# A change to a kernel

A Trainium2 kernel in raw Bass. Each change is traced through the code before it is run; then its result is given, and at the end why.

## The inputs

From the reference program:

~~~python
kernel_name = 'mk_adj_preln_d4_adj_256_5be0ea'
~~~

The reference program's inputs, by name, type and shape:

~~~text
x: float32 [4096, 256]
adj: int32 [4096, 4096]
L0_gnn_W: float32 [256, 256]
L0_gnn_a: float32 [4, 128]
L1_gnn_W: float32 [256, 256]
L1_gnn_a: float32 [512, 1]
L2_gnn_weights: float32 [4, 256, 64]
L2_gnn_biases: float32 [4, 64]
L2_gnn_phis: float32 [4, 128, 1]
L3_gnn_Wq: float32 [256, 256]
L3_gnn_bq: float32 [256]
L3_gnn_Wk: float32 [256, 256]
L3_gnn_bk: float32 [256]
L3_gnn_Wv: float32 [256, 256]
L3_gnn_bv: float32 [256]
~~~

## The kernel

This version passes the check below. Parts that the changes do not touch are left out, as marked.

~~~python
import concourse.bass as bass
from concourse import mybir
from contextlib import ExitStack
F32 = mybir.dt.float32
BF16 = mybir.dt.bfloat16
FP8 = mybir.dt.float8e4
I32 = mybir.dt.int32
I16 = mybir.dt.int16
ALU = mybir.AluOpType
ACT = mybir.ActivationFunctionType
AX = mybir.AxisListType.X
P = 128
N = 4096
D = 256
T = N // P
SLOTS = 24
KT = 10
EC = KT * P
FW = 1296
# ... lines 20 to 38 left out
def wide(ap, axis, n):
    a = ap.unsqueeze(axis)
    shape = list(a.shape)
    shape[axis] = n
    return a.to_broadcast(shape)
class Steps:
    def __init__(self, sem):
        self.sem, self.n = sem, 0
# ... lines 47 to 73 left out
class Dense:
    def __init__(self, nc, ctx, own, io):
        self.io = io
        sem = lambda n: ctx.enter_context(nc.semaphore("g_" + n))
        self.load, self.store, self.made = sem("load"), sem("store"), sem("made")
        self.w_load, self.v_load = sem("w_load"), sem("v_load")
        self.vec, self.act, self.mat = sem("vec"), sem("act"), sem("mat")
        sb = lambda n, s, d=F32: own.enter_context(nc.sbuf_tensor("d_" + n, s, d))
        dr = lambda n, s: nc.dram_tensor("d_" + n, s, F32).ap()
# ... lines 83 to 143 left out
    def scalar(self, e):
        io, st, c16 = self.io, self.st, self.c16
# ... lines 146 to 150 left out
        for L in LAYERS:
# ... lines 152 to 154 left out
            nv, _, ns = self.project_steps(L)
# ... lines 156 to 177 left out
            av, _, aa, al = self.attend_steps(L)
            hv, hp = self.head_steps(L)
            with e.Fori(0, T) as i:
                rows = bass.ds(i * P, P)
                if L.n == 3:
                    go(self.adj[:].rearrange("p (t n) -> p t n", t=T),
                       io["adj"].rearrange("(t p) n -> p t n", p=P)[:, :, rows]).then_inc(self.load, 16)
                    go(self.qT[:], self.qd[:, :, rows]).then_inc(self.load, 16)
                else:
                    go(self.adj[:], io["adj"][rows, :]).then_inc(self.load, 16)
# ... lines 188 to 209 left out
    def vector(self, e):
# ... lines 211 to 214 left out
        for L in LAYERS:
            H, hd = L.heads, L.hd
            if L.n < 3:
                e.wait_ge(self.w_load, 16 * sum(LOADS[0:L.n + 1]))
                e.wait_ge(self.made, 5)
                for s in (1, 0):
                    dst = D + (H if s == 0 else 0)
                    e.wait_ge(self.vec, v0)
                    e.tensor_tensor(c16[:, 0:2 * D].rearrange("p (k n) -> p k n", k=2), wx[:, :, 0:D],
                                    wide(ab[:, s, :], 1, 2), ALU.mult).then_inc(self.vec)
# ... lines 225 to 229 left out
                    if L.n == 2:
                        e.wait_ge(self.vec, v0)
                        e.tensor_tensor(c16[0:1, 0:D], bx[0:1, 0:D], ab[0:1, s, :], ALU.mult).then_inc(self.vec)
# ... lines 233 to 236 left out
            nv, np, _ = self.project_steps(L)
            with e.Fori(0, T) as i:
# ... lines 239 to 249 left out
                e.tensor_scalar(h[:], x[:], st[:, 6:7], st[:, 10:11], ALU.subtract, ALU.mult).then_inc(self.vec)
# ... lines 251 to 268 left out
            with e.Fori(0, T) as i:
                done = lambda n: e.wait_ge(self.vec, i * av + n)
                e.wait_ge(self.load, i * (16 * al) + 16 * (ld + first + self.head_loads(L)))
                if L.n == 3:
                    e.tensor_copy(c16[:], self.adj[:]).then_inc(self.vec)
                    for g in range(8):
                        e.wait_ge(self.mat, i * ap + (p0 + g + 1))
                        e.tensor_scalar(mk[:, 512 * g:512 * g + 512], ps[3 + g % 2][:], -1.0, 10000.0, ALU.add,
                                        ALU.mult).then_inc(self.vec)
                else:
# ... lines 279 to 284 left out
                    e.tensor_scalar(mk[:], mk[:], -1.0, L.big, ALU.add, ALU.mult).then_inc(self.vec)
                v = v0 + self.mask_steps(L)
                p = p0 + (8 if L.n == 3 else 0)
                for hh in range(H):
                    done(v)
                    if L.n == 3:
                        for g in range(8):
                            e.wait_ge(self.mat, i * ap + (p + g + 1))
                            e.scalar_tensor_tensor(c16[:, 512 * g:512 * g + 512], ps[5 + g % 2][:], 0.125,
                                                   mk[:, 512 * g:512 * g + 512], ALU.mult, ALU.add).then_inc(self.vec)
                        v, p = v + 8, p + 8
                    else:
# ... lines 297 to 299 left out
                        e.scalar_tensor_tensor(c16[:], c16[:], L.slope, c16[:], ALU.mult, ALU.max).then_inc(self.vec)
# ... lines 301 to 306 left out
                    e.tensor_scalar(st[:, 1:2], st[:, 0:1], -1.0, None, ALU.mult).then_inc(self.vec)
# ... lines 308 to 315 left out
                    e.tensor_scalar(y[:, hd * hh:hd * hh + hd], ps[2][:, 0:hd], st[:, 3:4], None,
                                    ALU.mult).then_inc(self.vec)
# ... lines 318 to 332 left out
    def tensor(self, e):
# ... lines 334 to 337 left out
        for L in LAYERS:
# ... lines 339 to 341 left out
            nv, np, _ = self.project_steps(L)
# ... lines 343 to 401 left out
class Sparse:
    def __init__(self, nc, ctx, io, ps):
        self.io, self.ps = io, ps
        sem = lambda n: ctx.enter_context(nc.semaphore("s_" + n))
        two = lambda n: [sem(n + "0"), sem(n + "1")]
        self.v = sem("v")
        self.vs = Steps(self.v)
        self.made, self.copied = sem("made"), sem("copied")
        self.adj_in, self.x_in = [sem(f"adj{n}") for n in range(4)], [sem(f"x{n}") for n in range(8)]
        self.w_in, self.w_ok, self.bs_in, self.bs_ok = sem("w_in"), sem("w_ok"), sem("bs_in"), sem("bs_ok")
        self.gw_in, self.squared, self.normsq, self.rooted_w = sem("gw_in"), sem("sq"), sem("nsq"), sem("rw")
        self.shifted_w, self.conv, self.keyed = sem("sw"), sem("conv"), sem("keyed")
        self.piled, self.worded, self.found = sem("piled"), sem("worded"), sem("found")
        self.lists, self.lists_out, self.ruled, self.offset = sem("lists"), sem("lists_out"), sem("ruled"), sem("off")
        self.voted, self.votes, self.flagged, self.flag = sem("voted"), sem("votes"), sem("flagged"), sem("flag")
        self.iotas, self.begun, self.signed, self.spanned = sem("iotas"), sem("begun"), sem("signed"), sem("spanned")
        self.split, self.rowed, self.taken, self.listed = sem("split"), sem("rowed"), sem("taken"), sem("listed")
        self.rel_t, self.irt_ok, self.seg_ok, self.seg_in = sem("rel_t"), sem("irt"), sem("seg_ok"), sem("seg_in")
        self.var_ok, self.rooted, self.normed = sem("var"), sem("rooted"), sem("normed")
        self.hidden, self.turned, self.hT_ok = sem("hidden"), sem("turned"), sem("hT")
        self.projected, self.tabbed, self.tab_out, self.si_ok = sem("proj"), sem("tabbed"), two("tab"), sem("si")
        self.q_proj, self.q0_ok, self.r_ok, self.q1_ok = sem("q_proj"), sem("q0"), sem("r"), sem("q1")
        self.q2_ok, self.q_st, self.q_in, self.q_exp, self.q_mul = sem("q2"), sem("q_st"), two("q_in"), sem("qe"), sem("qm")
        self.gat, self.d0_in = [sem(f"gat{n}") for n in range(8)], two("d0")
        self.expanded, self.raw_ok, self.dotted = sem("expanded"), sem("raw"), sem("dotted")
        self.turned_raw, self.shifted, self.back, self.p_ok = sem("traw"), sem("shifted"), sem("back"), sem("p")
# ... lines 428 to 441 stand in the diff
        self.xs = sb("xs", [P, T, D])
        self.ST = sb("ST", [P, T, EC], FP8)
        ji = sb("ji", [P, T * SLOTS])
        self.lst = ji[:].rearrange("p (t s) -> p t s", t=T)
        self.irel, self.idx = (ji[:, T * KT * n:T * KT * (n + 1)].rearrange("p (t k) -> p t k", t=T) for n in range(2))
# ... lines 447 to 460 left out
        with ExitStack() as tables:
# ... lines 462 to 482 left out
            with ExitStack() as own:
# ... lines 484 to 488 left out
                u = s2("u", [P, 2 * EC + T * 26 + 40 * 24 + 16])
                self.iotaE = u[:, 0:EC]
# ... lines 491 to 498 stand in the diff
            self.S = s2("S", [P, 4, 4, P])
            self.F = s2("F", [16, HE])
            self.d0 = s2("d0", [16, 2, HW], BF16)
            self.pw = s2("pw", [P, 2, 20])
# ... lines 503 to 506 left out
    def bank(self, b, a=0, n=512):
        return self.ps[:, 512 * b + a:512 * b + a + n]
    def rows(self, L, t, n=1):
# ... lines 510 to 522 left out
    def out_bank(self, L, t):
        w = 260 if L.n == 3 else D + L.heads
        o = self.bank(4 + t % 2, 0, w)
# ... lines 526 to 531 stand in the diff
    def sp_dma(self, e, out, src, sem):
        e.dma_start(out, src, allow_slow_non_contiguous=True).then_inc(sem, 16)
    def sp_weights(self, e, L):
        ab = self.tmp[:, 0, :].rearrange("p (s n) -> p s n", s=2)
        for out, src in weight_loads(L, self.io, self.wx, self.bx, ab):
            self.sp_dma(e, out, src, self.w_in)
    def sp_look(self, e):
        io = self.io
        x = io["x"].rearrange("(t p) d -> p t d", p=P)
        self.sp_dma(e, self.xs[:, 0:4, :], x[:, 0:4, :], self.x_in[0])
        self.sp_weights(e, LAYERS[0])
        for q in range(32):
            if q % 4 == 2 and q < 30:
                g = q // 4 + 1
                self.sp_dma(e, self.xs[:, 4 * g:4 * g + 4, :], x[:, 4 * g:4 * g + 4, :], self.x_in[g])
# ... lines 547 to 549 left out
            self.sp_dma(e, self.adj[:, r], io["adj"].rearrange("(b p) n -> p b n", p=P)[
                :, 8 * r:8 * r + 8, 512 * s:512 * s + 512], self.adj_in[r])
            if q == 4:
                for j, n in enumerate("qk"):
                    a = GW + D * j
                    self.sp_dma(e, self.wx[:, :, a:a + D], io["W" + n].rearrange("(k p) n -> p k n", p=P), self.gw_in)
                    self.sp_dma(e, self.bx[0:1, a:a + D], io["b" + n].unsqueeze(0), self.gw_in)
        e.wait_ge(self.lists, 1)
        self.sp_dma(e, self.tab_d[0].rearrange("(t p) d -> p t d", p=P)[:, :, D + 4:D + 4 + SLOTS // 2],
                    self.lst16.rearrange("p (t s) -> p t s", t=T), self.lists_out)
        e.wait_ge(self.flagged, 1)
        self.sp_dma(e, self.flag_d, self.flag_i(), self.flag)
    def flag_i(self):
        return self.flag_t[0:1, :]
    def sp_edges(self, e):
        e.wait_ge(self.seg_ok, 1)
        self.sp_dma(e, self.seg_d, self.segb, self.seg_in)
        e.wait_ge(self.seg_in, 16)
    def sp_d0(self, e, L, n):
# ... lines 569 to 571 left out
        for half in range(2):
            self.sp_dma(e, self.d0[half * 2 * H:(half + 1) * 2 * H, b, :],
                        wide(self.seg_d[2 * n:2 * n + 2, 512 * half:512 * half + HW], 1, H), self.d0_in[b])
    def sp_q_load(self, e, t):
        e.wait_ge(self.q_st, 16 * 16 if t < 2 else 16 * (t // 2 + 1))
        if t >= 2:
            e.wait_ge(self.q_exp, 5 * (t - 1))
        self.sp_dma(e, self.qs[:, t % 2, :], self.q_d[P * t:P * t + P, :], self.q_in[t % 2])
# ... lines 580 to 601 stand in the diff
            if L.n < 3:
                e.wait_ge(self.projected, T * (L.n + 1))
                self.sp_weights(e, LAYERS[L.n + 1])
            if L.n == 1:
                e.wait_ge(self.sym_ok, 1)
                self.sp_dma(e, self.sym_d, self.sym_i(), self.sym)
            if L.n == 2:
                e.wait_ge(self.bs_ok, 1)
                self.sp_dma(e, self.bs[1:2, :], self.bias_part(1), self.bs_in)
                e.wait_ge(self.bs_ok, 2)
                self.sp_dma(e, self.bs[2:3, :], self.bias_part(2), self.bs_in)
# ... lines 613 to 646 stand in the diff
        e.wait_ge(self.made, 1)
        e.affine_select(out=ident[:], in_=ident[:], compare_op=ALU.not_equal, fill=1.0, base=0, pattern=[[-1, P]],
                        channel_multiplier=1).then_inc(self.made)
# ... lines 650 to 667 left out
    def gp_edges(self, e):
        e.iota(self.iotaE, [[1, EC]], base=0, channel_multiplier=0,
# ... lines 670 to 678 left out
    def gp_gather(self, e, L, t):
# ... lines 680 to 684 left out
        if t >= L.ring:
            e.wait_ge(self.agg, 3 * (T * L.n + t - L.ring + 1))
# ... lines 687 to 701 left out
    def act_look(self, e):
        e.wait_ge(self.made, 3)
        e.activation(self.onesb[:], self.ones[0:3, :], ACT.Copy).then_inc(self.copied)
        e.activation(self.identb[:], self.ident[:], ACT.Copy).then_inc(self.copied)
        e.wait_ge(self.shifted_w, 1)
        e.activation(self.bits[:, 0:8], self.bits_i[:].bitcast(F32), ACT.Copy).then_inc(self.copied)
        e.activation(self.bits[:, 8:9], self.ones[:, 0:1], ACT.Copy).then_inc(self.copied)
        e.wait_ge(self.made, 8)
        e.activation(self.wrow[:], self.wrow_f[:].rearrange("p r w -> p (r w)"), ACT.Copy).then_inc(self.copied)
        for q in range(32):
# ... lines 712 to 715 left out
            e.activation(self.a8[:, q % 2], self.adj[:, r], ACT.Copy, saturate=False).then_inc(self.conv)
# ... lines 717 to 729 left out
            if q == 19:
# ... lines 731 to 734 left out
                e.activation(w[0:1, 0, :], self.bank(5)[0:1, :], ACT.Sqrt, scale=256.0).then_inc(self.rooted_w)
# ... lines 736 to 738 left out
    def act_keys(self, e, s):
# ... lines 740 to 743 left out
        e.activation(self.keys[:, s % 2].rearrange("p j (r w) -> p j r w", w=8), words[:, :, :, 0:8],
                     ACT.Copy).then_inc(self.keyed)
        e.activation(self.piles[:, s % 2], words[:, :, :, 8], ACT.Copy).then_inc(self.keyed)
    def act_hidden4(self, e, m):
# ... lines 748 to 750 left out
        for j in range(2):
            t = 2 * m + j
            e.activation(self.hb[:, j, :], self.xs[:, t, :], ACT.Relu, bias=st[:, 44 + t % 4:45 + t % 4],
                         scale=st[:, 40 + t % 4:41 + t % 4]).then_inc(self.hidden)
# ... lines 755 to 766 left out
    def act_hidden(self, e, l, m):
# ... lines 768 to 775 left out
        for j in range(2):
            t = 2 * m + j
            h = self.tbt[:, t % 4, 0:D] if l == 1 else self.hb[:, j, :]
            e.activation(h, self.xs[:, t, :], ACT.Relu, bias=st[:, 22 + j:23 + j],
                         scale=st[:, 20 + j:21 + j]).then_inc(self.hidden)
    def act_turned(self, e, l, m):
# ... lines 782 to 785 left out
        e.activation(self.hT[:].rearrange("p j k m -> p (j k m)"), self.bank(6), ACT.Copy).then_inc(self.hT_ok)
    def act_rows(self, e, l, m):
        L = LAYERS[l]
        H = L.heads
        cols = D + 2 * H
        if l == 3:
            for j in range(2):
# ... lines 793 to 796 left out
                e.activation(kv, self.bank(7), ACT.Copy).then_inc(self.tabbed)
# ... lines 798 to 804 left out
        for j in range(2):
            t = 2 * m + j
            e.wait_ge(self.projected, T * l + t + 1)
            if l == 1:
                e.activation(self.hw(m)[:, j, :], self.bank(7, 0, D), ACT.Copy)
                e.activation(self.tbt[:, t % 4, D:cols], self.bank(7, D, 2 * H), ACT.Copy).then_inc(self.tabbed)
            else:
                e.activation(self.tbt[:, t % 4, 0:cols], self.bank(7, 0, cols), ACT.Copy).then_inc(self.tabbed)
# ... lines 813 to 816 left out
    def act_q0(self, e, m):
        e.wait_ge(self.q_proj, 2 * m + 2)
        e.wait_ge(self.q_st, 16 * m)
        e.activation(self.qs[:, :, 0:D], self.bank(0).rearrange("p (j d) -> p j d", j=2), ACT.Copy,
                     scale=0.125).then_inc(self.q0_ok)
    def hw(self, m):
        return self.tmp[:, 1 + m % 2, :].rearrange("p (j d) -> p j d", j=2)
# ... lines 824 to 846 stand in the diff
    def act_double(self, e, n):
        raw = self.sc[:].rearrange("p (k n) -> p k n", k=KT)
        twice = self.sc2[:].rearrange("p (k s n) -> p k s n", k=HC, s=2)
        e.wait_ge(self.dotted, 10 * (n + 1))
        for s in range(2):
            m = e.activation(twice[:, :, s, :], raw[:, 4 * s:4 * s + HC, :], ACT.Copy)
        m.then_inc(self.raw_ok)
    def act_exp(self, e, L, n):
        H, G = L.heads, 16 * L.n + n
        pt = self.bank(2, 0, HC * 4 * H).rearrange("p (k s t h) -> p k s t h", k=HC, s=2, t=2)
# ... lines 857 to 862 stand in the diff
        to = self.p_bank(L)
        if n:
            e.wait_ge(self.weighed, 96 * max(L.n - 1, 0) + 6 * n)
        e.activation(to[:, 0:5], pt[:, 0:5, 0], ACT.Exp)
        e.activation(to[:, 5:10], pt[:, 1:6, 1], ACT.Exp).then_inc(self.p_ok)
# ... lines 868 to 876 left out
        m.then_inc(self.p_ok)
    def act_layer(self, e, L, lo, hi):
        l = L.n + 1
        if lo == 0:
            if L.n == 3:
                self.act_double(e, 0)
# ... lines 883 to 902 stand in the diff
                self.act_exp(e, L, n + 1)
            if L.n == 0:
# ... lines 905 to 927 left out
    def vec_weights(self, e, L):
# ... lines 929 to 944 left out
        for s in (1, 0):
            dst = D + (H if s == 0 else 0)
            e.tensor_tensor(prod, wx[:, :, 0:D], wide(ab[:, s, :], 1, 2), ALU.mult).then_inc(self.v)
# ... lines 948 to 951 left out
            if L.n == 2:
                e.tensor_tensor(prod[0:1, 0, :], bx[0:1, 0:D], ab[0:1, s, :], ALU.mult).then_inc(self.v)
# ... lines 954 to 957 left out
        e.nop().then_inc(self.w_ok)
    def bias_part(self, n):
        return self.tmp[0:1, n, 0:384].bitcast(BF16)
    def vec_stats(self, e, t):
        j, st = t % 2, self.stat
        e.bn_stats(st[:, 6 * j:6 * j + 6], self.xs[:, t, :]).then_inc(self.v)
# ... lines 964 to 973 left out
    def vec_norm(self, e, l, m):
# ... lines 975 to 980 left out
        e.scalar_tensor_tensor(st[:, 22:24], mv[:, :, 0], -1.0, st[:, 20:22], ALU.mult, ALU.mult).then_inc(self.normed)
    def vec_si(self, e, l, m):
        L, vs = LAYERS[l], self.vs
# ... lines 984 to 998 left out
    def vec_r(self, e, m):
        e.wait_ge(self.q0_ok, m + 1)
        e.scalar_tensor_tensor(self.qr, self.bank(0).rearrange("p (j d) -> p j d", j=2), 0.125, self.qs[:, :, 0:D],
                               ALU.mult, ALU.subtract).then_inc(self.r_ok)
# ... lines 1003 to 1025 left out
    def vec_norm4(self, e, s):
# ... lines 1027 to 1030 left out
        for j in range(4):
            e.bn_stats(st[:, 6 * j:6 * j + 6], self.xs[:, 4 * s + j, :]).then_inc(self.v)
# ... lines 1033 to 1042 left out
        e.scalar_tensor_tensor(st[:, 44:48], mv[:, :, 0], -1.0, st[:, 40:44], ALU.mult, ALU.mult).then_inc(self.normed)
# ... lines 1044 to 1060 left out
    def vec_decode(self, e, s):
# ... lines 1062 to 1073 left out
        e.tensor_scalar(base, wf, 16.0, -134.0, ALU.mult, ALU.add).then_inc(self.v)
# ... lines 1075 to 1086 left out
        e.tensor_tensor(top[:], exp[:], wide(base.rearrange("p (j n) -> p j n", j=4), 2, DEEP), ALU.add).then_inc(self.v)
        e.wait_ge(self.v, vs.up())
        e.scalar_tensor_tensor(self.cand[:].rearrange("p j c -> p (j c)"), all_(exp[:]), 0.0, all_(top[:]), ALU.is_gt,
                               ALU.mult).then_inc(self.v)
# ... lines 1091 to 1093 left out
    def vec_bound(self, e):
# ... lines 1095 to 1097 left out
        e.scalar_tensor_tensor(b, b, -1.0, b, ALU.mult, ALU.max).then_inc(self.v)
# ... lines 1099 to 1101 left out
        e.tensor_tensor(b[:, 0:D], b[:, 0:D], b[:, D:2 * D], ALU.mult).then_inc(self.v)
# ... lines 1103 to 1109 left out
    def vec_decide(self, e):
# ... lines 1111 to 1119 left out
        e.tensor_tensor(flat, lst, wide(sm[:, 0, :], 2, SLOTS), ALU.is_equal).then_inc(self.v)
# ... lines 1121 to 1123 left out
        e.tensor_tensor(sm[:, 3, :], sm[:, 1, :], deg[:], ALU.is_equal).then_inc(self.v)
        vs.up()
        e.wait_ge(self.offset, 1)
        e.tensor_scalar(sm[:, 4, :], self.bank(0, T, T), float(EC), None, ALU.is_le).then_inc(self.v)
        vs.up()
        e.tensor_copy(sm[:, 5, :], self.bank(0, 0, T)).then_inc(self.v)
# ... lines 1130 to 1139 left out
        e.tensor_scalar(self.flag_i(), self.bank(0, 64, 1)[0:1, :], float(3 * N + 1), None,
                        ALU.is_equal).then_inc(self.flagged)
    def vec_span(self, e, t):
        sm = self.small
        e.wait_ge(self.signed, t + 1)
        e.scalar_tensor_tensor(self.ST[:, t, :], self.iotaE, sm[:, 6, t:t + 1], self.sgn[:, t % 2, :], ALU.is_lt,
                               ALU.is_equal, saturate=False).then_inc(self.spanned)
    def vec_edges(self, e):
# ... lines 1148 to 1150 left out
        e.tensor_scalar(sm[:, 7, :], sm[:, 5, :], -1.0, 0.5, ALU.mult, ALU.add).then_inc(self.begun)
# ... lines 1152 to 1163 left out
        for g in range(8):
# ... lines 1165 to 1171 left out
            e.tensor_tensor(kk4, wide(self.eix[:], 1, 4), B[:, :, :, 24], ALU.subtract).then_inc(self.v)
            vs.up()
            e.tensor_copy(self.irel[:, 4 * g:4 * g + 4, :], B[:, :, :, 25]).then_inc(self.v)
            e.wait_ge(self.v, vs.up())
            e.tensor_tensor(self.eq, wide(self.i24[:], 1, 40), wide(self.kk[:], 2, SLOTS), ALU.is_equal).then_inc(self.v)
            e.wait_ge(self.v, vs.up())
            e.tensor_tensor(eq4, eq4, B[:, :, :, 0:24], ALU.mult).then_inc(self.taken)
# ... lines 1179 to 1183 left out
        seg, irt = self.seg, self.irt
        e.memset(seg, SEG).then_inc(self.v)
        vs.up()
# ... lines 1187 to 1192 stand in the diff
        e.tensor_scalar(seg[:, 1:EC], seg[:, 1:EC], SEG, None, ALU.mult).then_inc(self.v)
        e.wait_ge(self.v, vs.up())
        e.tensor_copy(self.segb, seg).then_inc(self.seg_ok)
    def vec_scores(self, e, L, n):
# ... lines 1197 to 1201 left out
        sx = self.bank(3, 0, 3 * KT * 2 * H)
# ... lines 1203 to 1213 left out
        for s in range(2):
            m = e.scalar_tensor_tensor(twice[:, :, s, :], raw[:, 4 * s:4 * s + HC, :], L.slope,
                                       raw[:, 4 * s:4 * s + HC, :], ALU.mult, ALU.max)
# ... lines 1217 to 1219 left out
    def vec_dots(self, e, t):
        L = LAYERS[3]
# ... lines 1222 to 1226 left out
        for c in range(6):
            x = 5 * t + c
            part = lambda x: self.tmp[:, x % 3, :].rearrange("p (k d) -> p k d", k=2)
            if c < 5:
# ... lines 1231 to 1233 left out
                e.tensor_tensor(part(x), self.bank((0, 6)[x % 2]).rearrange("p (k d) -> p k d", k=2),
                                g4[:, 0, 2 * c:2 * c + 2, 0:D], ALU.mult).then_inc(self.q_mul)
# ... lines 1236 to 1252 left out
    def vec_mutual(self, e, n):
        vs, L = self.vs, LAYERS[0]
# ... lines 1255 to 1257 left out
        irel = self.irel[:, 2 * n:2 * n + 2, :].rearrange("p t k -> p (t k)")
        own, hit = self.own[:, 1, :], self.hit[:]
        e.wait_ge(self.iotas, 5)
        e.scalar_tensor_tensor(own, irel, float(2 * P * n), self.own[:, 0, :], ALU.add, ALU.add).then_inc(self.v)
        e.wait_ge(self.v, vs.up())
        e.wait_ge(self.lists_out, 16)
        e.tensor_tensor(met, theirs, wide(own, 2, SLOTS), ALU.is_equal).then_inc(self.v)
# ... lines 1265 to 1267 left out
        e.scalar_tensor_tensor(hit, hit, -1.0, irel, ALU.add, ALU.mult).then_inc(self.v)
# ... lines 1269 to 1272 left out
        return self.missed[0:1, 17:18].bitcast(I32)
    def vec_symmetric(self, e):
        e.wait_ge(self.v, self.vs.n)
# ... lines 1276 to 1281 stand in the diff
        vv = g4[:, 0, :, v0:v0 + D].rearrange("p k (h d) -> p k h d", h=H)
        p = self.p_bank(L)[:, :, t % 2, :]
# ... lines 1284 to 1289 stand in the diff
        _, ov, op = self.out_bank(L, t)
        x, y, em = self.xs[:, t, :], self.y, self.em
        rc = self.rc[:, t % 2, 0:H]
        e.wait_ge(self.agg, 3 * g + 3)
        e.reciprocal(rc, op).then_inc(self.v)
        e.wait_ge(self.v, vs.up())
        if L.n == 1:
            e.scalar_tensor_tensor(x, ov, rc, x, ALU.mult, ALU.add).then_inc(self.evac)
            e.wait_ge(self.evac, g + 1)
            return
        e.tensor_tensor(y[:].rearrange("p (h d) -> p h d", h=H), ov.rearrange("p (h d) -> p h d", h=H),
                        wide(rc, 2, L.hd), ALU.mult).then_inc(self.evac)
        e.wait_ge(self.evac, g + 1)
        if L.n == 0:
# ... lines 1304 to 1307 left out
            e.scalar_tensor_tensor(x, em, -1.0, x, ALU.add, ALU.add).then_inc(self.x_new)
        else:
            e.tensor_tensor(x, x, y[:], ALU.add).then_inc(self.x_new)
        e.wait_ge(self.x_new, T * max(L.n - 1, 0) + t + 1)
    def vec_layer(self, e, L, lo, hi):
        l = L.n + 1
        if lo == 0:
# ... lines 1315 to 1323 left out
            if L.n == 0:
                self.vec_mutual(e, 0)
# ... lines 1326 to 1332 stand in the diff
                if n < 15:
                    self.vec_dots(e, 2 * n + 3)
# ... lines 1335 to 1376 left out
    def pe_look(self, e):
        e.wait_ge(self.copied, 5)
        for q in range(32):
            s, r, m = q // 4, q % 4, q // 2
            e.wait_ge(self.conv, q + 1)
            if r == 0:
                e.wait_ge(self.keyed, 2 * s)
                for j in range(4):
                    e.matmul(self.bank(j, 0, 9 * T), self.onesb[0:1, :], self.wrow[:], start=True, stop=False)
# ... lines 1386 to 1405 left out
        e.matmul(self.bank(0, T, T), self.ones[:], self.deg[:], start=True, stop=True).then_inc(self.offset)
# ... lines 1407 to 1409 left out
    def pe_edges(self, e):
# ... lines 1411 to 1428 left out
        e.wait_ge(self.irt_ok, 1)
# ... lines 1430 to 1437 left out
    def pe_project(self, e, l, m):
# ... lines 1439 to 1445 left out
        for j in range(2):
# ... lines 1447 to 1449 left out
            o = self.bank(7, 0, b - a)
# ... lines 1451 to 1457 left out
    def pe_q(self, e, m):
        e.wait_ge(self.r_ok, m)
        for j in range(2):
            o = self.bank(0, D * j, D)
# ... lines 1462 to 1464 left out
    def pe_expand(self, e, L, n):
        H = L.heads
        sx = self.bank(3, 0, 3 * KT * 2 * H)
        e.wait_ge(self.si_ok, 16 * L.n + n + 1)
        for t in range(2):
            for k in range(KT):
                o = 3 * (k * 2 * H + t * H)
                m = e.matmul(sx[:, o:o + 3 * H].rearrange("p (s h) -> p s h", s=3),
                             self.ST[:, 2 * n + t, P * k:P * k + P], self.si3[:, 2 * n + t, :, 0:H], start=True, stop=True)
        m.then_inc(self.expanded)
    def pe_expand_q(self, e, x):
# ... lines 1476 to 1480 left out
        for i in range(2):
            for s in range(3):
                k = 2 * c + i
                m = e.matmul(self.bank((0, 6)[x % 2], D * i, D), self.ST[:, t, P * k:P * k + P],
                             self.qs[:, t % 2, D * s:D * s + D], start=(s == 0), stop=(s == 2))
        m.then_inc(self.q_exp)
    def pe_turn(self, e, L, n):
# ... lines 1488 to 1491 left out
        e.wait_ge(self.p_ok, 2 * G)
# ... lines 1493 to 1495 left out
    def pe_turn_back(self, e, L, n):
        H, G = L.heads, 16 * L.n + n
        pt, F = self.bank(2, 0, HC * 4 * H), self.F[0:4 * H, :]
        e.wait_ge(self.shifted, G + 1)
        for k in range(HC):
            m = e.transpose(pt[:, 4 * k * H:4 * (k + 1) * H], F[:, P * k:P * k + P], self.ident[0:4 * H, 0:4 * H])
# ... lines 1502 to 1512 stand in the diff
        g, (many, k0) = U // 3, self.many(U)
        o, _, _ = self.out_bank(L, t)
        lo = D - 4 if L.n == 3 else 0
        g4 = self.rows(L, t)
        if L.n == 1:
            e.wait_ge(self.ones_ok, t // 2 + 1)
# ... lines 1519 to 1528 stand in the diff
            k = k0 + i
            m = e.matmul(o, self.S[:, z, i, :], g4[:, 0, k, lo:lo + o.shape[1]], start=(k == 0), stop=(k == KT - 1))
        m.then_inc(self.agg)
    def pe_layer(self, e, L, lo, hi):
        l = L.n + 1
        if lo == 0:
            if L.n == 1:
                e.wait_ge(self.missed_ok, 1)
                e.matmul(self.bank(2, 0, 1)[0:1, :], self.missed[:, 16:17], self.ones[:, 0:1], start=True,
# ... lines 1538 to 1551 left out
        for n in range(lo, hi):
# ... lines 1553 to 1575 left out
            if n == 15:
                if L.n == 2:
                    self.pe_q(e, 14)
                self.pe_hidden(e, l, 15)
                self.pe_project(e, l, 15)
                if L.n == 2:
# ... lines 1582 to 1595 stand in the diff
        if n < 15:
            if n < 14:
                self.pe_expand_q(e, x + 5)
# ... lines 1599 to 1604 left out
SPLIT = 4
def program(nc, x, adj, W0, a0, W1, a1, weights, biases, phis, Wq, bq, Wk, bk, Wv, bv, out):
    io = dict(x=x, adj=adj, W0=W0, a0=a0, W1=W1, a1=a1, weights=weights, biases=biases, phis=phis,
              Wq=Wq, bq=bq, Wk=Wk, bk=bk, Wv=Wv, bv=bv, out=out)
    with ExitStack() as ctx:
        ps = ctx.enter_context(nc.psum_tensor("ps", [P, 4096], F32))
        with ExitStack() as own:
            general = Dense(nc, ctx, own, io)
            general.ps = [ps[:, 512 * n:512 * n + 512] for n in range(8)]
        halt = ctx.enter_context(nc.semaphore("halt"))
        s = Sparse(nc, ctx, io, ps)
        L0, L1, L2, L3 = LAYERS
        block = ctx.enter_context(nc.Block())
        def chosen(e, sem, flag):
            e.wait_ge(sem, 16)
            return e.value_load(flag, min_val=0, max_val=1)
        @block.sync
        def _(e):
            s.sp_look(e)
            with e.If(chosen(e, s.flag, s.flag_d)):
                s.sp_edges(e)
                s.sp_layer(e, L0, 0, 16)
                s.sp_layer(e, L1, 0, SPLIT)
                with e.If(chosen(e, s.sym, s.sym_d)):
# ... lines 1629 to 1640 stand in the diff
            with e.If(chosen(e, s.flag, s.flag_d)):
                s.gp_edges(e)
                s.gp_layer(e, L0, 0, 16)
                s.gp_layer(e, L1, 0, SPLIT)
                with e.If(chosen(e, s.sym, s.sym_d)):
                    s.gp_layer(e, L1, SPLIT, 16)
                    s.gp_layer(e, L2, 0, 16)
                    s.gp_layer(e, L3, 0, 16)
                with e.Else():
# ... lines 1650 to 1660 stand in the diff
            s.act_look(e)
            with e.If(chosen(e, s.flag, s.flag_d)):
                s.act_edges(e)
                s.act_layer(e, L0, 0, 16)
                s.act_layer(e, L1, 0, SPLIT)
                with e.If(chosen(e, s.sym, s.sym_d)):
                    s.act_layer(e, L1, SPLIT, 16)
                    s.act_layer(e, L2, 0, 16)
                    s.act_layer(e, L3, 0, 16)
                with e.Else():
# ... lines 1671 to 1684 stand in the diff
            s.vec_look(e)
            with e.If(chosen(e, s.flag, s.flag_d)):
                s.vec_edges(e)
                s.vec_layer(e, L0, 0, 16)
                s.vec_layer(e, L1, 0, SPLIT)
                with e.If(chosen(e, s.sym, s.sym_d)):
                    s.vec_layer(e, L1, SPLIT, 16)
                    s.vec_layer(e, L2, 0, 16)
                    s.vec_layer(e, L3, 0, 16)
                with e.Else():
# ... lines 1695 to 1705 stand in the diff
            s.pe_look(e)
            with e.If(chosen(e, s.flag, s.flag_d)):
                s.pe_edges(e)
                s.pe_layer(e, L0, 0, 16)
                s.pe_layer(e, L1, 0, SPLIT)
                with e.If(chosen(e, s.sym, s.sym_d)):
                    s.pe_layer(e, L1, SPLIT, 16)
                    s.pe_layer(e, L2, 0, 16)
                    s.pe_layer(e, L3, 0, 16)
# ... lines 1715 to 1725 stand in the diff
def kernel(**inputs):
    import numpy as _np
    import concourse.bacc as _bacc
# ... lines 1729 to 1740 left out
~~~

## The check

Each version is built for the chip and then run in the instruction-level simulator with its race detector on. The run must end, and the outputs must be finite and agree with the reference within bounds. A version can fail by a data race, a semaphore race, a deadlock, NaN or inf, wrong values, a read of memory that it has not written, or a refusal by the build. The simulator fills memory that was never written with NaN and refuses most reads of bytes that still belong to an earlier tile.

## Change 1, to the kernel above

~~~diff
--- before.py
+++ after.py
@@ -428,14 +428,13 @@
         self.ones_ok, self.weighed, self.staged, self.S_ok, self.agg = (sem(n) for n in ("one", "wei", "sta", "S", "agg"))
         self.evac, self.x_new, self.ex_in, self.ex_out = sem("evac"), sem("x_new"), sem("ex_in"), sem("ex_out")
         self.missed_ok, self.met_sum, self.sym_ok, self.sym = sem("missed"), sem("met"), sem("sym_ok"), sem("sym")
-        self.S_io = [sem(f"S_io{n}") for n in range(4)]
+        self.ruler = sem("ruler")
         self.out = sem("out")
         dr = lambda n, s, d=F32: nc.dram_tensor("s_" + n, s, d).ap()
         self.flag_d, self.sym_d = dr("flag", [1, 1], I32), dr("sym", [1, 1], I32)
         self.seg_d = dr("segments", [T, FW], BF16)
         self.tab_d = [dr(f"tab{L.n}", [N, L.row]) for L in LAYERS]
         self.q_d = dr("q", [N, 3 * D], BF16)
-        self.S_d = dr("onehot", [T, P, EC])
         def sb(n, s, d=F32, c=ctx):
             return c.enter_context(nc.sbuf_tensor("s_" + n, s, d))
         self.ident, self.ones, self.identb = sb("ident", [P, P]), sb("ones", [P, P]), sb("identb", [P, P], BF16)
@@ -491,8 +490,8 @@
                 self.sgn = u[:, EC:2 * EC].bitcast(BF16).rearrange("p (b n) -> p b n", b=2)
                 self.rl = u[:, 2 * EC:2 * EC + T * 26].rearrange("p (t s) -> p t s", t=T)
                 self.eq = u[:, 2 * EC + T * 26:2 * EC + T * 26 + 960].rearrange("p (c s) -> p c s", c=40)
-                self.irt, self.seg = u[0:T, 0:EC], u[0:T, EC:EC + FW]
-                self.segb = u[0:T, EC + FW:EC + FW + FW // 2].bitcast(BF16)
+                self.segb, self.seg = u[0:T, 0:FW // 2].bitcast(BF16), u[0:T, EC:EC + FW]
+                self.irt = u[0:T, 2 * EC + T * 26 + 40 * 24 + 16 - EC:]
         with ExitStack() as own:
             s2 = lambda n, s, d=F32: sb(n, s, d, own)
             self.gb = s2("gb", [P, LOW + RING * KT * LAYERS[0].row])
@@ -526,6 +525,8 @@
         return (o, o[:, 4:260], o[:, 0:4]) if L.n == 3 else (o, o[:, 0:D], o[:, D:w])
     def p_bank(self, L):
         return self.bank({0: 0, 2: 1, 3: 1}[L.n], 0, KT * 2 * L.heads).rearrange("p (k t h) -> p k t h", k=KT, t=2)
+    def ramp(self):
+        return self.bank(1, 128, P)
     def many(self, U):
         u = U % 3
         return min(4, KT - 4 * u), 4 * u
@@ -580,22 +581,10 @@
     def sp_q_store(self, e, m):
         e.wait_ge(self.q2_ok, m + 1)
         self.sp_dma(e, self.q_d.rearrange("(t p) d -> p t d", p=P)[:, 2 * m:2 * m + 2, :], self.qs[:], self.q_st)
-    def S_part(self, U):
-        many, k = self.many(U)
-        return (self.S[:, U % 4, 0:many, :].rearrange("p i n -> p (i n)"),
-                self.S_d[U // 3 % T, :, P * k:P * (k + many)])
-    def sp_S_store(self, e, U):
-        here, there = self.S_part(U)
-        e.wait_ge(self.S_ok, U + 1)
-        self.sp_dma(e, there, here, self.S_io[U % 4])
-    def sp_S_load(self, e, U):
-        here, there = self.S_part(U)
-        e.wait_ge(self.S_io[U % 4], 16 * (U // 4))
-        e.wait_ge(self.agg, U - 3)
-        self.sp_dma(e, here, there, self.S_io[U % 4])
-    def sp_out(self, e, t):
-        e.wait_ge(self.x_new, 64 + t + 1)
-        self.sp_dma(e, self.io["out"][P * t:P * t + P, :], self.xs[:, t, :], self.out)
+    def sp_out(self, e, n):
+        e.wait_ge(self.x_new, 64 + 2 * n + 2)
+        self.sp_dma(e, self.io["out"].rearrange("(t p) d -> p t d", p=P)[:, 2 * n:2 * n + 2, :],
+                    self.xs[:, 2 * n:2 * n + 2, :], self.out)
     def sp_layer(self, e, L, lo, hi):
         if lo == 0:
             self.sp_d0(e, L, 0)
@@ -613,34 +602,24 @@
             if L.n == 3:
                 for t in range(3):
                     self.sp_q_load(e, t)
-            if L.n:
-                for U in range(96 * L.n, 96 * L.n + 4):
-                    self.sp_S_load(e, U)
         for n in range(lo, hi):
             if n < 15:
                 self.sp_d0(e, L, n + 1)
             if L.n == 3:
                 for t in range(2 * n + 3, min(2 * n + 5, T)):
                     self.sp_q_load(e, t)
-            for U in range(96 * L.n + 6 * n, 96 * L.n + 6 * n + 6):
-                if L.n == 0:
-                    self.sp_S_store(e, U)
-                elif U + 4 < 96 * (L.n + 1):
-                    self.sp_S_load(e, U + 4)
             if L.n == 2 and n > 1:
                 self.sp_q_store(e, n - 2)
             if L.n == 3:
                 if n:
-                    self.sp_out(e, 2 * n - 2)
-                    self.sp_out(e, 2 * n - 1)
+                    self.sp_out(e, n - 1)
         if hi == 16:
             if L.n == 2:
                 self.sp_q_store(e, 14)
                 self.sp_q_store(e, 15)
             if L.n == 3:
-                self.sp_out(e, 30)
-                self.sp_out(e, 31)
-                e.wait_ge(self.out, 16 * T)
+                self.sp_out(e, 15)
+                e.wait_ge(self.out, 16 * 16)
     def gp_look(self, e):
         ident = self.ident
         e.memset(ident[:], 0.0).then_inc(self.made)
@@ -824,23 +803,13 @@
     def act_q1(self, e, m):
         e.wait_ge(self.r_ok, m + 1)
         e.activation(self.qs[:, :, D:2 * D], self.qr, ACT.Copy).then_inc(self.q1_ok)
-    def act_stage(self, e, L, t):
-        for U in range(3 * (T * L.n + t), 3 * (T * L.n + t) + 3):
-            z, (many, k) = U % 4, self.many(U)
-            if L.n == 0:
-                e.wait_ge(self.staged, U + 1)
-                if U >= 4:
-                    e.wait_ge(self.agg, U - 3)
-                    e.wait_ge(self.S_io[z], 16 * (U // 4))
-                e.activation(self.S_part(U)[0], self.bank(1, 0, P * many), ACT.Copy).then_inc(self.S_ok)
-            else:
-                e.wait_ge(self.S_io[z], 16 * (U // 4 + 1))
-                e.wait_ge(self.p_ok, 2 * (16 + t // 2 + 1))
-                for i in range(many):
-                    o = (k + i) * 2 + t % 2
-                    m = e.activation(self.S[:, z, i, :], self.S[:, z, i, :], ACT.Copy,
-                                     scale=self.pw[:, t // 2 % 2, o:o + 1])
-                m.then_inc(self.S_ok)
+    def act_stage(self, e, t):
+        for U in range(3 * (3 * T + t), 3 * (3 * T + t) + 3):
+            many, _ = self.many(U)
+            e.wait_ge(self.staged, U - 9 * T + 1)
+            e.wait_ge(self.agg, U - 3)
+            e.activation(self.S[:, U % 4, 0:many, :].rearrange("p i n -> p (i n)"), self.bank(7, 0, P * many),
+                         ACT.Copy).then_inc(self.S_ok)
     def act_exp_elu(self, e, t):
         e.wait_ge(self.ex_in, t + 1)
         e.activation(self.em, self.em, ACT.Exp).then_inc(self.ex_out)
@@ -857,6 +826,8 @@
         e.wait_ge(self.back, G + 1)
         if L.n == 1:
             to = self.pw[:, n % 2, :].rearrange("p (k t h) -> p k t h", k=KT, t=2)
+            if n >= 2:
+                e.wait_ge(self.S_ok, 3 * T + 6 * (n - 1))
             for s in range(2):
                 e.activation(to[:, 5 * s:5 * s + 5], pt[:, s:s + 5, s], ACT.Exp).then_inc(self.p_ok)
             return
@@ -883,20 +854,18 @@
             self.act_exp(e, L, 0)
         for n in range(lo, hi):
             if L.n == 3:
+                self.act_stage(e, 2 * n)
+                self.act_stage(e, 2 * n + 1)
                 if n < 15:
                     self.act_double(e, n + 1)
                     self.act_exp(e, L, n + 1)
                 continue
-            if L.n < 2:
-                self.act_stage(e, L, 2 * n)
             if L.n == 0:
                 self.act_exp_elu(e, 2 * n)
             if 0 < n < 15:
                 self.act_hidden(e, l, n - 1)
                 if L.n == 2 and n > 1:
                     self.act_q1(e, n - 2)
-            if L.n < 2:
-                self.act_stage(e, L, 2 * n + 1)
             if 0 < n < 15:
                 self.act_turned(e, l, n - 1)
             if n < 14:
@@ -1187,6 +1156,8 @@
         e.wait_ge(self.rel_t, 1)
         e.tensor_copy(irt, self.ps[0:T, 0:EC]).then_inc(self.irt_ok)
         e.wait_ge(self.irt_ok, 1)
+        e.tensor_copy(self.ramp(), self.iotaE[:, 1:P + 1]).then_inc(self.ruler)
+        e.wait_ge(self.irt_ok, 1)
         e.wait_ge(self.v, vs.n)
         e.tensor_tensor(seg[:, 1:EC], irt[:, 1:EC], irt[:, 0:EC - 1], ALU.not_equal).then_inc(self.v)
         e.wait_ge(self.v, vs.up())
@@ -1276,6 +1247,21 @@
         e.reduce_sum(self.missed[:, 16:17], self.missed[:, 0:16], AX).then_inc(self.missed_ok)
         e.wait_ge(self.met_sum, 1)
         e.tensor_scalar(self.sym_i(), self.bank(2, 0, 1)[0:1, :], 0.0, None, ALU.is_equal).then_inc(self.sym_ok)
+    def vec_onehot(self, e, L, U):
+        t, z, (many, k0) = U // 3 % T, U % 4, self.many(U)
+        e.wait_ge(self.ruler, 1)
+        if U >= 4:
+            e.wait_ge(self.agg, U - 3)
+        if L.n != 1:
+            e.tensor_tensor(self.S[:, z, 0:many, :], wide(self.ramp(), 1, many), wide(self.irel[:, t, k0:k0 + many], 2, P),
+                            ALU.is_equal).then_inc(self.S_ok)
+            return
+        e.wait_ge(self.p_ok, 2 * (16 + t // 2 + 1))
+        for i in range(many):
+            o = (k0 + i) * 2 + t % 2
+            m = e.tensor_scalar(self.S[:, z, i, :], self.ramp(), self.irel[:, t, k0 + i:k0 + i + 1],
+                                self.pw[:, t // 2 % 2, o:o + 1], ALU.is_equal, ALU.mult)
+        m.then_inc(self.S_ok)
     def vec_weigh(self, e, L, t):
         H, v0 = L.heads, D if L.n == 3 else 0
         g4 = self.rows(L, t)
@@ -1284,6 +1270,8 @@
         e.wait_ge(self.p_ok, 2 * (16 * L.n + t // 2) + 1)
         for u in range(3):
             k0, k1 = 4 * u, min(4 * u + 4, KT)
+            if L.n < 3:
+                self.vec_onehot(e, L, 3 * (T * L.n + t) + u)
             e.tensor_tensor(vv[:, k0:k1], vv[:, k0:k1], wide(p[:, k0:k1, :], 3, L.hd), ALU.mult).then_inc(self.weighed)
     def vec_finish(self, e, L, t):
         vs, H, g = self.vs, L.heads, T * L.n + t
@@ -1326,7 +1314,10 @@
             if L.n == 3:
                 self.vec_dots(e, 2)
         for n in range(lo, hi):
-            if L.n != 1:
+            if L.n == 1:
+                for U in range(3 * (T + 2 * n), 3 * (T + 2 * n) + 6):
+                    self.vec_onehot(e, L, U)
+            else:
                 self.vec_weigh(e, L, 2 * n)
                 self.vec_weigh(e, L, 2 * n + 1)
             if L.n == 3:
@@ -1502,11 +1493,10 @@
         m.then_inc(self.back)
     def pe_stage(self, e, L, U):
         t, (many, k) = U // 3 % T, self.many(U)
-        if U:
-            e.wait_ge(self.S_ok, U)
+        e.wait_ge(self.S_ok, U)
         for i in range(many):
             a = P * (k + i)
-            m = e.matmul(self.bank(1, P * i, P), self.ST[:, t, a:a + P], self.identb[:], start=True, stop=True)
+            m = e.matmul(self.bank(7, P * i, P), self.ST[:, t, a:a + P], self.identb[:], start=True, stop=True)
         m.then_inc(self.staged)
     def pe_add(self, e, L, U):
         t, u, z = U // 3 % T, U % 3, U % 4
@@ -1519,10 +1509,7 @@
         else:
             e.wait_ge(self.weighed, 96 * max(L.n - 1, 0) + 3 * t + u + 1)
             e.wait_ge(self.p_ok, 2 * (g // 2 + 1))
-        if L.n < 2:
-            e.wait_ge(self.S_ok, U + 1)
-        else:
-            e.wait_ge(self.S_io[z], 16 * (U // 4 + 1))
+        e.wait_ge(self.S_ok, U + 1)
         if u == 0 and g >= 2:
             e.wait_ge(self.evac, g - 1)
         for i in range(many):
@@ -1582,14 +1569,13 @@
                     self.pe_q(e, 15)
     def pe_tile(self, e, L, U):
         for i in range(3):
-            if L.n == 0 and i == 0:
-                self.pe_stage(e, L, U)
-            if L.n == 0 and i < 2:
-                self.pe_stage(e, L, U + i + 1)
             self.pe_add(e, L, U + i)
     def pe_last_group(self, e, L, n, U):
         x = 5 * (2 * n + 3)
+        self.pe_stage(e, L, U)
         for i in range(6):
+            if i < 5:
+                self.pe_stage(e, L, U + i + 1)
             self.pe_add(e, L, U + i)
             if 1 <= i <= 3 and n < 15:
                 self.pe_expand_q(e, x + 1 + i)
@@ -1629,12 +1615,6 @@
                     s.sp_layer(e, L1, SPLIT, 16)
                     s.sp_layer(e, L2, 0, 16)
                     s.sp_layer(e, L3, 0, 16)
-                with e.Else():
-                    for U in range(96 + 6 * SPLIT, 96 + 6 * SPLIT + 4):
-                        e.wait_ge(s.S_io[U % 4], 16 * (U // 4 + 1))
-                    e.nop().then_inc(halt)
-            with e.Else():
-                e.nop().then_inc(halt)
         @block.gpsimd
         def _(e):
             s.gp_look(e)
@@ -1650,11 +1630,11 @@
                     for t in range(2 * SPLIT, 2 * SPLIT + 8):
                         e.wait_ge(s.gat[t % 8], s.landed(L1, t))
                     e.nop().then_inc(halt)
-                    e.wait_ge(halt, 5)
+                    e.wait_ge(halt, 4)
                     general.gpsimd(e)
             with e.Else():
                 e.nop().then_inc(halt)
-                e.wait_ge(halt, 5)
+                e.wait_ge(halt, 4)
                 general.gpsimd(e)
         @block.scalar
         def _(e):
@@ -1671,14 +1651,14 @@
                     for m in (SPLIT - 3, SPLIT - 2):
                         e.wait_ge(s.tab_out[m % 2], s.stored(2, m))
                     e.nop().then_inc(halt)
-                    e.wait_ge(halt, 5)
+                    e.wait_ge(halt, 4)
                     general.scalar(e)
             with e.Else():
                 for m in (14, 15):
                     e.wait_ge(s.tab_out[m % 2], s.stored(0, m))
                 e.wait_ge(s.lists_out, 16)
                 e.nop().then_inc(halt)
-                e.wait_ge(halt, 5)
+                e.wait_ge(halt, 4)
                 general.scalar(e)
         @block.vector
         def _(e):
@@ -1695,11 +1675,11 @@
                     e.wait_ge(s.normed, 24 + SPLIT - 1)
                     e.wait_ge(s.var_ok, 24 + SPLIT)
                     e.nop().then_inc(halt)
-                    e.wait_ge(halt, 5)
+                    e.wait_ge(halt, 4)
                     general.vector(e)
             with e.Else():
                 e.nop().then_inc(halt)
-                e.wait_ge(halt, 5)
+                e.wait_ge(halt, 4)
                 general.vector(e)
         @block.tensor
         def _(e):
@@ -1715,11 +1695,11 @@
                 with e.Else():
                     e.wait_ge(s.projected, 2 * T + 2 * SPLIT - 2)
                     e.nop().then_inc(halt)
-                    e.wait_ge(halt, 5)
+                    e.wait_ge(halt, 4)
                     general.tensor(e)
             with e.Else():
                 e.nop().then_inc(halt)
-                e.wait_ge(halt, 5)
+                e.wait_ge(halt, 4)
                 general.tensor(e)
 _INS = ["x", "adj", "L0_gnn_W", "L0_gnn_a", "L1_gnn_W", "L1_gnn_a", "L2_gnn_weights", "L2_gnn_biases", "L2_gnn_phis",
         "L3_gnn_Wq", "L3_gnn_bq", "L3_gnn_Wk", "L3_gnn_bk", "L3_gnn_Wv", "L3_gnn_bv"]
~~~

### Trace

**1. Hunks in order.**
- Semaphores and DRAM: `S_io` x4 and `S_d` go; `ruler` arrives.
- `u`: `segb` moves to columns 0..647 and `irt` to the last EC columns; `seg` stays.
- `ramp()`: bank 1, columns 128..255.
- SP: one-hot stores and loads go; `sp_out` moves two tiles per DMA.
- ACT: `act_stage` now serves layer 3 only, from bank 7; the layer 1 `act_exp` gains an `S_ok` wait on `pw`; stage calls leave layers 0 and 1.
- Vector: writes `ramp`, gains `vec_onehot`, called in `vec_weigh` (layers 0, 2) and at the head of each layer 1 trip.
- PE: `pe_stage` uses bank 7 in layer 3; `pe_add` always waits on `S_ok`; `pe_tile` stops staging.
- `halt`: SP's increments go; the count becomes 4.

**2. `u` in numbers.** EC = 1280 and T*26 = 832, so the width is 2560+832+960+16 = 4368. `irt` is 3088..4367, `seg` 1280..2575, `segb` 0..647: disjoint. `irt` now covers part of `rl` (2560..3391) and `eq` (3392..4351). `irt` is written after `rel_t`, following the edge loop on the Vector queue. The last readers of `rl` and `eq` stand partly in left-out lines, as does what opens the first gather over this storage; nothing printed shows either still pending.

**3. Does the ramp still find its iota?** Formerly `irt` overwrote `iotaE`. Now `e.tensor_copy(self.ramp(), self.iotaE[:, 1:P + 1])` reads columns 1..128, and `segb`, which covers them, is written later on the same queue after waits on `v`. Bank 1 was part of `self.ps[0:T, 0:EC]`; the ramp is written after that read, with a wait on `irt_ok`. It is an fp32 write to PSUM, which VectorE may make.

**4. Are the values a one-hot?** `irel` is compared with 1..128. `vec_mutual` multiplies `hit - 1` by `irel`, so a zero marks padding and real rows count from 1. Padding matches nothing. The tables behind `irel` are left out, but the ramp's shift by one fits this use. `irel` lives in `ji[:, 0:320]`, beside the `idx` half, outside the overlaid storage.

**5. Operands.** `tensor_tensor` has the ramp in PSUM and `irel` in SBUF: one PSUM tensor input, as the Trainium skill's PSUM page requires. The layer 1 `tensor_scalar` has two fp32 pointer scalars, one dtype. Shapes are [128, many, 128] with many 4, 4, 2.

**6. Can bank 1 collide?** Layers 2 and 3 have `p_bank` in bank 1, 20*H columns; `F` of 16 partitions holds 4*H, so H is at most 4 and 80 columns stop short of 128. Disjoint columns are not enough: the PSUM page says two engines on one bank and quadrant collide whatever the bytes.
In layer 2, `act_exp(n)` waits for `weighed` at 96+6n. The last such increment follows every one-hot of group n-1 on Vector's strict FIFO. Group n's one-hots come after `vec_weigh`'s wait on the first `p_ok`. For n = 0 there is no `weighed` wait; `back` needs PE work built on layer 2's first scores, which need tables made from finished layer 1 rows, after layer 1's one-hots. The second `p_ok` part of `act_exp` is left out; Vector already read `p` in that bank in the same window, so the one-hots add no new interval. Layer 3 does not read the ramp.

**7. S slots.** U = 0..3 need no `agg` wait. U = 4 waits for `agg >= 1`, so add 0 has freed slot 0; U = 287 waits for 284, freeing slot 3 from U = 283. PE waits for `S_ok >= U+1`.

**8. Two producers on `S_ok`.** Vector increments 288 times, then ACT. ACT's first stage waits for `staged >= 1`; PE's `pe_stage(288)` waits for `S_ok >= 288`. No ACT increment can stand in for a Vector one.

**9. Bank 7 in layer 3.** PE stages U, then stages U+1 only after `S_ok >= U+1`, when ACT has read bank 7. On the last trip, U = 378, it stages 378..383 and ACT waits for `staged` 91..96. The earlier user is `act_rows` of l = 3, before layer 3 on ACT's queue. `act_double` follows it and feeds `raw_ok`, a prerequisite of group 0's score turn, though PE's exact wait line is left out.

**10. `pw`.** For n = 2, ACT waits for `S_ok >= 96+6`, the end of group 0, which used the same half; n = 15 waits for 180, the end of group 13. Vector waits for `p_ok` of 2*(16+n+1), both increments of group n.

**11. Can the new `agg` waits deadlock?** In group n the last one-hot, 6n+5, needs add 6n+1. That add belongs to tile 2n and needs `evac` for tile 2n-2. ACT's `act_exp_elu(2n)` in trip n fits finishes made in their own trip, so tile 2n-2 is evacuated earlier. The adds need `weighed` 6n+1 and 6n+2, issued by Vector before the blocked one-hot. PE's order of turn and tiles, and the maker of `ones_ok` in layer 1, stand in left-out lines; a cycle would need a PE wait on later Vector work before tile 2n. No printed line forms one.

In layer 3, ACT stages group n before `act_double(n+1)`. Its `dotted` wait needs query expansions issued inside `pe_last_group(n)`, so the stages belong before it. `vec_weigh` no longer makes one-hots there, and its `weighed` increments do not need ACT's stages.

**12. Halt and output.** Four engines increment `halt` and four wait for 4. SP's removed waits covered `S_io` DMAs that no longer exist; its old `nop` did not cover other transfers' landing. ACT still waits for `lists_out` in the outer branch. `sp_out(n)` waits for `x_new` 64+2n+2, 96 at n = 15; 16 DMAs give 256, the awaited `16 * 16`.

**13. Weighing.** The riskiest new access is Vector's ramp read in bank 1 beside ACT's exponentials in layer 2. It is closed by `e.wait_ge(self.weighed, 96 * max(L.n - 1, 0) + 6 * n)` and the `p_ok` wait. Remaining doubt is a cycle through unseen PE and Vector order, then storage reuse under `irt`. The forecast is a pass.

Verdict before the run: it passes the check (chance of passing: 76 in 100).

### Result

The version passed the check.

## Why change 1 passed

A near version produced NaN or inf:

~~~text
NonfiniteError: s_rc has 2304 nonfinite elements, 7.03125%
~~~

From that version to this one:

~~~diff
--- before.py
+++ after.py
@@ -491,6 +491,6 @@
                 self.rl = u[:, 2 * EC:2 * EC + T * 26].rearrange("p (t s) -> p t s", t=T)
                 self.eq = u[:, 2 * EC + T * 26:2 * EC + T * 26 + 960].rearrange("p (c s) -> p c s", c=40)
-                self.irt, self.seg = u[0:T, 0:EC], u[0:T, EC:EC + FW]
-                self.segb = u[0:T, EC + FW:EC + FW + FW // 2].bitcast(BF16)
+                self.segb, self.seg = u[0:T, 0:FW // 2].bitcast(BF16), u[0:T, EC:EC + FW]
+                self.irt = u[0:T, 2 * EC + T * 26 + 40 * 24 + 16 - EC:]
         with ExitStack() as own:
             s2 = lambda n, s, d=F32: sb(n, s, d, own)
~~~

The change could most easily break where `e.tensor_copy(self.ramp(), self.iotaE[:, 1:P + 1])` reads the ruler. Just before it, `e.tensor_copy(irt, ...)` writes EC = 1280 columns on partitions 0 to 31.

In the near version `irt` is `u[0:T, 0:EC]`, the same bytes as `iotaE` on those partitions. The copy follows with a wait on `irt_ok`, so no race arises: the ramp takes `irt` data on 32 of 128 partitions. One-hot rows there then compare `irel` with the wrong numbers. Likely some destinations lose every edge, their `op` sums are 0, and `e.reciprocal(rc, op)` gives inf. That fits `s_rc has 2304 nonfinite elements`; the message names only the buffer that showed it.

In this version `irt` starts at 4368 - 1280 = 3088, past `iotaE` (0 to 1279) and `seg` (1280 to 2575). `segb` now lies over `iotaE` in columns 0 to 647, but it is written after the ramp copy on VectorE's queue, behind waits on `v` that cover that copy.

The kernel before the change also had `irt` over `iotaE`. That did no harm there: no printed line is seen to read `iotaE` after `irt` is written, though the call of its reader `vec_span` is left out.

The rule comes from the code: a new read of overlaid storage must come before the next name over those bytes writes.

The trace in hindsight. The forecast was right. Step 3 decided it: it asked whether the iota survives until the ramp copy, and step 2's columns (3088..4367 against 0..1279) answer it. Step 13 then put the main risk elsewhere, on bank 1 in layer 2.

Step 11 says "`vec_weigh` no longer makes one-hots there"; before the change it made none in any layer.

Steps 2, 6, 9 and 11 leaned on left-out lines: the last readers of `rl` and `eq`, the second `p_ok` part of `act_exp`, and PE's order of turns and tiles. Step 4's meaning of zero in `irel` was inferred. The pass settles these doubts for the simulated run only; the chip was not run.

To carry over. When a change adds a late read of a buffer that shares storage with others, list every name over those columns and partitions, and check that none writes before the read, even where semaphores order the two.
